# A change to a kernel

A Trainium2 kernel in raw Bass for eight cores. Each change is traced through the code before it is run; then its result is given, and at the end why.

## The inputs

The reference program's inputs, by name, type and shape, before any split over the cores:

~~~text
L0_attn_hidden_states: float32 [8, 256, 128]
L0_attn_W_qkv: float32 [2048, 128]
L0_attn_conv_w: float32 [2048, 1, 4]
L0_attn_W_z: float32 [1024, 128]
L0_attn_W_b: float32 [16, 128]
L0_attn_W_a: float32 [16, 128]
L0_attn_dt_bias: float32 [16]
L0_attn_A_log: float32 [16]
L0_attn_norm_weight: float32 [64]
L0_attn_W_out: float32 [128, 1024]
L0_ffn_Win: float32 [128, 64]
L0_ffn_bin_: float32 [64]
L0_ffn_W1: float32 [64, 16]
L0_ffn_b1: float32 [64, 16]
L0_ffn_W2: float32 [64, 16]
L0_ffn_b2: float32 [64]
L0_ffn_Wout: float32 [64, 128]
L0_ffn_bout: float32 [128]
L1_attn_Wq: float32 [16, 128, 64]
L1_attn_Wk: float32 [16, 128, 64]
L1_attn_Wv: float32 [16, 128, 64]
L1_attn_Wp: float32 [1024, 128]
L1_attn_bp: float32 [128]
L1_attn_rel_table: float32 [33, 16]
L1_ffn_Wg: float32 [128, 8]
L1_ffn_We: float32 [8, 128, 128]
L1_ffn_be: float32 [8, 128]
~~~

## The kernel

This version passes the check below. Parts that the changes do not touch are left out, as marked.

~~~python
from contextlib import ExitStack
import concourse.bass as bass
from concourse import mybir
ALU = mybir.AluOpType
ACT = mybir.ActivationFunctionType
F32 = mybir.dt.float32
AX_X, AX_XY = mybir.AxisListType.X, mybir.AxisListType.XY
PART = 128
BANK = 512
TOKENS = 2 * PART
WIDTH = 128
LN_EPS = 1e-5
RMS_EPS = 1e-6
MASKED = -1e30
HEADS, KH, REP, DK, TAPS = 16, 8, 2, 64, 4
KEYS, VALS = KH * DK, HEADS * DK
# ... lines 17 to 22 left out
MIDS, INNER = 64, 16
TILES = MIDS * INNER // PART
AHEADS, AD, MAX_REL = 16, 64, 16
# ... lines 26 to 28 left out
EXPERTS, TOP = 8, 2
TINY = 1e-37
class Banks:
    def __init__(self, nc, ctx):
        self.all = ctx.enter_context(nc.psum_tensor("psum", [PART, 8 * BANK], F32))
# ... lines 34 to 36 left out
        self.products, self.finishes, self.place, self.turn = [0] * 8, [0] * 8, {}, 0
        self.last = [(s, 0) for s in range(8)]
    def take(self, name, finishes=1, at=None, also=(), fills=1):
# ... lines 40 to 44 left out
        self.finishes[s] += finishes
        for x in (s, *also):
            self.last[x] = (s, self.finishes[s])
        self.place[name] = (s, self.products[s], free, self.finishes[s])
        return self.tiles[s]
    def tile(self, name):
        return self.tiles[self.place[name][0]]
    def filled(self, name):
        return self.filled_sem[self.place[name][0]]
    def used(self, name):
        return self.used_sem[self.place[name][0]]
    def free_at(self, name):
        return [(self.used_sem[s], value) for s, value in self.place[name][2]]
    def filled_at(self, name, short=0):
        s, product, _, _ = self.place[name]
        return self.filled_sem[s], product - short
    def used_at(self, name, short=0):
        s, _, _, finishes = self.place[name]
        return self.used_sem[s], finishes - short
class LayerNorm:
    def __init__(self, nc, ctx, name, eps):
        self.nc, self.eps = nc, eps
        def sb(what, n):
            return [ctx.enter_context(nc.sbuf_tensor(f"{name}_{what}{g}", [PART, n], F32)) for g in range(2)]
        self.stats, self.mv, self.rstd = sb("stats", 6), sb("mv", 2), sb("rstd", 1)
# ... lines 70 to 75 left out
    def run_root(self, act, g):
        act.wait_ge(self.moments, 2 * g + 2)
        self.nc.scalar.activation(self.rstd[g][:], self.mv[g][:, 1:2], ACT.Ln, bias=self.eps).then_inc(self.roots, 1)
        act.wait_ge(self.roots, 2 * g + 1)
        self.nc.scalar.activation(self.rstd[g][:], self.rstd[g][:], ACT.Exp, scale=-0.5).then_inc(self.roots, 1)
    def run_output(self, dve, g, dst, src):
        dve.wait_ge(self.moments, 2 * g + 2)
        dve.wait_ge(self.roots, 2 * g + 2)
        return self.nc.vector.tensor_scalar(dst, src, self.mv[g][:, 0:1], self.rstd[g][:], ALU.subtract, ALU.mult)
def heads_of(ap, d=DK):
    return ap.rearrange("p (n d) -> p n d", d=d)
def sandwich(nc, ins, out):
    with ExitStack() as ctx:
        def sb(name, shape):
            return ctx.enter_context(nc.sbuf_tensor(name, shape, F32))
        def sem(name):
            return ctx.enter_context(nc.semaphore(name))
# ... lines 93 to 100 left out
                return flat_part.rearrange("p (a b) -> p a b", b=shape[1])
            return flat_part.rearrange("p (a b c) -> p a b c", b=shape[1], c=shape[2])
        banks = Banks(nc, ctx)
        ident, ones, eps = sb("ident", [PART, PART]), sb("ones", [1, PART]), sb("eps", [PART, 2])
        before = sb("before", [PART, EXPERTS, EXPERTS])
        of_chunk = sb("of_chunk", [PART, 3])
        x_res = sb("x_res", [PART, 2, WIDTH])
# ... lines 108 to 113 stand in the diff
        bout_row, out_bias = sb("bout_row", [1, WIDTH]), sb("out_bias", [1, WIDTH])
        wq, wk, wv = part_of(wqkv, 0, AHEADS * AD), part_of(wqkv, AHEADS * AD, AHEADS * AD), wz
        bp_row = sb("bp_row", [1, WIDTH])
        wg, be_rows = sb("wg", [PART, EXPERTS]), sb("be_rows", [EXPERTS, WIDTH])
        minus_A = sb("minus_A", [PART, 2])
        xn = sb("xn", [PART, 2, WIDTH])
        xnT_pad = sb("xnT_pad", [PART, TAPS - 1 + TOKENS])
        xnT = xnT_pad[:, TAPS - 1:]
        yk_yq = sb("yk_yq", [PART, 8 * TOKENS])
        yk, yq = part_of(yk_yq, 0, KT, TOKENS), part_of(yk_yq, KT * TOKENS, KT, TOKENS)
        lanes_in, soft, beta = sb("lanes_in", [PART, 2, CH]), sb("soft", [PART, 3, CH]), sb("beta", [PART, CH])
        first_decay = sb("first_decay", [PART, 1])
        head_l, edges, others = sb("head", [PART, CH]), sb("edges", [PART, 3, LANES]), sb("others", [PART, 3, LANES])
        head64, tail64, tail_first, span_decay, head_out = (
            sb(n, [PART, LANES]) for n in ("head64", "tail64", "tail_first", "span_decay", "head_out"))
        chunk_tiles, D_tile, BK_tile = (sb(n, [PART, 6144]) for n in ("chunk_tiles", "D", "BK"))
        T_tiles, M_tiles = sb("T_tiles", [PART, 4 * HEADS * PART]), sb("M_tiles", [PART, 2 * HEADS * PART])
# ... lines 131 to 134 left out
        q_taps = [sb("q_tap", [PART, KT, TOKENS])] + [part_of(chunk_tiles, 4096 + n * 1024, KT, TOKENS) for n in range(2)]
# ... lines 136 to 141 left out
        S = [None] + [part_of(T_tiles, 7168 + n % 2 * 512, KT, REP * DK) for n in range(3)]
# ... lines 143 to 146 left out
        V, Z = (sb(n, [PART, SPANS, 512]) for n in ("V", "Z"))
        U = V
        ssq, rms = (sb(n, [PART, SPANS, OWN_HEADS]) for n in ("ssq", "rms"))
        HT = sb("HT", [PART, VT, TOKENS])
        delta = [sb(f"delta{g}", [PART, WIDTH]) for g in range(2)]
        fxn = axn = mxn = [xn[:, g, :] for g in range(2)]
        fxT = axT = mxT = [xnT[:, g * PART:(g + 1) * PART] for g in range(2)]
        hidden = [part_of(T_tiles, (2 + g) * HEADS * PART, TILES, PART) for g in range(2)]
        qT, kT, AV = ([part_of(D_tile, (2 * n + g) * 8 * PART, 8, PART) for g in range(2)] for n in range(3))
        probs = [part_of(yk_yq, i * 2 * TOKENS, 2, TOKENS) for i in range(AHEAD)]
        bias = part_of(BK_tile, 0, AHEADS, TOKENS)
        wp = part_of(BK_tile, AHEADS * TOKENS, AHEADS * AD)
        we = part_of(BK_tile, AHEADS * TOKENS + AHEADS * AD, EXPERTS * WIDTH)
        least = [sb(f"least{i}", [PART, 2]) for i in range(AHEAD)]
        sums, recip = ([sb(f"{n}{g}", [PART, AHEADS]) for g in range(2)] for n in ("sums", "recip"))
        PT = part_of(T_tiles, 0, AHEADS, TOKENS)
        AO, AOT = ([part_of(M_tiles, (2 * n + g) * AHEADS * AD, AHEADS * AD) for g in range(2)] for n in range(2))
        row_max, row_sum = ([sb(f"{n}{g}", [PART, 1]) for g in range(2)] for n in ("row_max", "row_sum"))
        prob, rank, chosen, gates = ([sb(f"{n}{g}", [PART, EXPERTS]) for g in range(2)]
                                     for n in ("prob", "rank", "chosen", "gates"))
        above = [sb(f"above{g}", [PART, EXPERTS, EXPERTS]) for g in range(2)]
        gatesT = [sb(f"gatesT{g}", [EXPERTS, PART]) for g in range(2)]
        mixed = [[sb(f"mixed{g}{i}", [PART, WIDTH]) for i in range(2)] for g in range(2)]
        norm_in, norm_delta, norm_f, norm_fo, norm_a, norm_ao, norm_m, norm_mo = (
# ... lines 171 to 178 stand in the diff
        decay_spread, scanned, edged, total_kept, scales, decays_ready = (
            sem(n) for n in ("decay_spread", "decays_scanned", "edges_turned", "total_kept", "scales_made", "decays_ready"))
        tapped, conv, silu, q_conv, q_silu = sem("tapped"), sem("conv"), sem("silu"), sem("q_conv"), sem("q_silu")
        v_scaled, kk_turned, D_scaled, B_made = sem("v_scaled"), sem("kk_turned"), sem("D_scaled"), sem("B_made")
        head_turned, crossed_keys, head_kept = sem("head_turned"), sem("crossed_keys"), sem("head_kept")
        T_steps, T_turned, halves, inverse, inverse_head, D_turned, queries = (
            sem(n) for n in ("T_steps", "T_turned", "T_halves", "T_whole", "T_head_made", "D_turned", "queries_made"))
        state, state_kept, solved, outputs, gated, squared, summed, rooted, h_ready = (
            sem(n) for n in ("state", "state_kept", "solved", "outputs_summed", "gated", "squared", "summed", "rooted", "h_ready"))
# ... lines 188 to 194 stand in the diff
        stored = sem("stored")
        def half(h):
            return slice(h * BANK, (h + 1) * BANK)
        def head(n):
            return slice(n * DK, (n + 1) * DK)
        def side(s):
            return slice(s * DK, (s + 1) * DK)
# ... lines 202 to 215 left out
        def scale_of(ap, C):
            return ap.rearrange("p (r n C) -> p C n r", r=REP, C=SPANS)[:, C].unsqueeze(3).to_broadcast([PART, KT, REP, DK])
# ... lines 218 to 226 left out
        with nc.Block() as block:
            @block.tensor
            def _(pe):
                banks.take("solve", at=0, also=(1,), fills=0)
                pe.wait_ge(made, 2)
                def begin(name, **how):
                    ps = banks.take(name, **how)
                    for sem_of, value in banks.free_at(name):
                        pe.wait_ge(sem_of, value)
                    return ps
                def transposed(name, src, n=1):
                    ps = begin(name)
# ... lines 239 to 241 left out
                def project(name, col, at):
                    ps = begin(name, at=at)
# ... lines 244 to 248 left out
                ps = begin("xT", at=5)
# ... lines 250 to 254 left out
                pe.wait_ge(in_k, 16)
                for i in range(2):
                    project(f"k{i}", KEYS + 2 * i * PART, 3 + i)
                pe.wait_ge(in_small, 48)
                ps = begin("gates", at=6)
# ... lines 260 to 266 left out
                pe.wait_ge(in_q, 16)
# ... lines 268 to 328 left out
                pe.wait_ge(in_z, 16)
# ... lines 330 to 401 left out
                def from_state(C):
                    ps = begin(f"ts{C}", at=2)
# ... lines 404 to 407 left out
                def to_state(C):
                    ps = begin(f"ds{C}", at=4)
# ... lines 410 to 412 left out
                def outputs_in(C):
                    ps = begin(f"o{C}", at=3)
# ... lines 415 to 453 left out
                def tail_out(g):
                    ps = begin(f"delta{g}")
# ... lines 456 to 462 left out
                ps = begin("ffn_bias")
                pe.wait_ge(in_ffn, 16 * 6)
                nc.tensor.matmul(ps[0:1, 0:WIDTH], b2_col[:], wout_raw[:], start=True, stop=True
                                 ).then_inc(banks.filled("ffn_bias"), 1)
                tail_turn(0)
                tail_out(0)
                def ffn_norm(g):
                    pe.wait_ge(f_normed, g + 1)
# ... lines 471 to 478 stand in the diff
                                                    start=True, stop=True)
                        last.then_inc(banks.filled(f"hid{g}{i}"), 1)
                def ffn_out(g):
                    ps = begin(f"ffn{g}")
                    pe.wait_ge(w2_scaled, 1)
                    pe.wait_ge(bias_row, 1)
                    nc.tensor.matmul(ps[:, 0:WIDTH], ones[:], out_bias[:], start=True, stop=False)
                    for c in range(TILES):
                        if c % 4 == 0:
                            pe.wait_ge(*banks.used_at(f"hid{g}{c // 4}"))
                        last = nc.tensor.matmul(ps[:, 0:WIDTH], hidden[g][:, c, :], w2_out[:, c, :], start=False,
                                                stop=(c == TILES - 1))
                    last.then_inc(banks.filled(f"ffn{g}"), 1)
# ... lines 492 to 494 left out
                def queries_keys(g, i):
                    pe.wait_ge(*banks.used_at(f"aT{g}"))
                    pe.wait_ge(in_attn, 16 * 4)
                    for name, w in (("aq", wq), ("ak", wk)):
                        ps = begin(f"{name}{g}{i}")
# ... lines 500 to 504 left out
                def attn_values(g):
                    for i in range(2):
                        ps = begin(f"av{g}{i}")
                        nc.tensor.matmul(ps[:], axT[g][:], wv[:, half(i)], start=True, stop=True
                                         ).then_inc(banks.filled(f"av{g}{i}"), 1)
                def score_two(g, j):
# ... lines 511 to 514 left out
                    for i in (j, j + 1):
                        begin(f"s{g}{i}")
# ... lines 517 to 526 left out
                def turn(g, j):
                    ps = begin(f"P{g}{j}")
# ... lines 529 to 535 left out
                def values(g, h):
                    ps = begin(f"pv{g}{h}")
# ... lines 538 to 552 left out
                def attn_out(g):
                    pe.wait_ge(in_wp, 16)
                    ps = begin(f"attn{g}")
# ... lines 556 to 561 left out
                    last.then_inc(banks.filled(f"attn{g}"), 1)
# ... lines 563 to 565 left out
                def moe_logits(g):
                    pe.wait_ge(in_moe, 32)
# ... lines 568 to 571 left out
                def moe_experts(g):
                    pe.wait_ge(in_we, 16)
# ... lines 574 to 582 left out
                def moe_shift(g):
                    ps = begin(f"be{g}")
# ... lines 585 to 646 left out
            def _(sp):
                sp.dma_start(x_res[:], ins["x"].rearrange("g p w -> p g w")).then_inc(in_x, 16)
                sp.dma_start(wqkv[:, KEYS:2 * KEYS], ins["wk0"]).then_inc(in_k, 16)
                sp.dma_start(small[:], ins["small"]).then_inc(in_small, 16)
                sp.dma_start(wba[:], ins["wba"]).then_inc(in_small, 16)
                sp.dma_start(dt_A[:], ins["dt_A"]).then_inc(in_small, 16)
                sp.dma_start(wqkv[:, 0:KEYS], ins["wq0"]).then_inc(in_q, 16)
                sp.dma_start(wqkv[:, 2 * KEYS:], ins["wv0"]).then_inc(in_v, 16)
                sp.dma_start(wv_taps.rearrange("p t c -> p (t c)"), ins["v_taps"].rearrange("t c -> (t c)").unsqueeze(0)
                             .to_broadcast([PART, TAPS * VALS])).then_inc(in_taps, 16)
                sp.dma_start(wz[:], ins["wz"]).then_inc(in_z, 16)
                for dst, name in ((ffn_cols, "ffn_cols"), (win_rep, "win_rep"), (w2_out, "wout_rep"), (b2_col, "b2"),
# ... lines 659 to 664 stand in the diff
                sp.dma_start(we[:], ins["we"]).then_inc(in_we, 16)
                sp.dma_start(bias[:], bass.AP(tensor=ins["distance_rows"].tensor, offset=PART - 1,
                                              ap=[[SPAN - 1, PART], [PART * SPAN, AHEADS], [1, TOKENS]])
                             ).then_inc(in_bias, 16)
                sp.wait_ge(*banks.filled_at("q1"))
                sp.wait_ge(v_scaled, TAPS)
                sp.wait_ge(*banks.filled_at("z3"))
                for dst, name in ((wq, "wq"), (wk, "wk"), (wv, "wv"), (bp_row, "bp")):
                    sp.dma_start(dst[:], ins[name]).then_inc(in_attn, 16)
                for g in range(2):
                    sp.wait_ge(res_moe, g + 1)
                    sp.dma_start(out[g * PART:(g + 1) * PART, :], x_res[:, g, :]).then_inc(stored, 16)
                sp.wait_ge(stored, 32)
            @block.gpsimd
            def _(pool):
# ... lines 680 to 694 left out
                nc.gpsimd.tensor_tensor(D_beta[:], D_ch[:], beta[:].unsqueeze(1).to_broadcast([PART, CH, CH]), ALU.mult
# ... lines 696 to 700 left out
                nc.gpsimd.tensor_scalar(tail_first[:], tail_q, first, None, ALU.mult).then_inc(decays_ready, 1)
                pool.wait_ge(total_kept, 3)
                nc.gpsimd.tensor_tensor(tail64[:], tail_q, others[:, 1, :], ALU.mult).then_inc(scales, 1)
                nc.gpsimd.tensor_tensor(head64[:], head_q, others[:, 2, :], ALU.mult).then_inc(scales, 1)
                nc.gpsimd.tensor_tensor(span_decay[:], total_q, others[:, 0, :], ALU.mult).then_inc(scales, 1)
                pool.wait_ge(scales, 3)
                pool.sem_inc(scales, 1)
                pool.wait_ge(in_v, 16)
                pool.wait_ge(in_taps, 16)
                pool.wait_ge(B_made, 1)
                for tap in range(TAPS):
                    nc.gpsimd.tensor_tensor(wv_taps[:, tap, :], wv_taps[:, tap, :], wqkv[:, 2 * KEYS:], ALU.mult
# ... lines 713 to 715 left out
                for back_by in range(1, TAPS):
# ... lines 717 to 719 left out
                    nc.gpsimd.tensor_tensor(dst, dst, q_taps[back_by - 1][:, :, 0:TOKENS - back_by], ALU.add).then_inc(q_conv, 1)
                pool.wait_ge(in_ffn, 16 * 6)
                nc.gpsimd.tensor_tensor(w2_out[:], w2_out[:], ffn_cols[:, 2, :].unsqueeze(2)
                                        .to_broadcast([PART, TILES, WIDTH]), ALU.mult).then_inc(w2_scaled, 1)
# ... lines 724 to 729 left out
                nc.gpsimd.tensor_tensor(D_cross, head_rows, tail_first[:].unsqueeze(2).to_broadcast([PART, LANES, CH]), ALU.mult
# ... lines 731 to 733 left out
                nc.gpsimd.tensor_tensor(kk_cross.rearrange("p (r x) i -> p r x i", r=REP),
                                        kk_kept.unsqueeze(1).to_broadcast([PART, REP, KT * SPANS, CH]),
                                        D_cross.rearrange("p (r x) i -> p r x i", r=REP), ALU.mult).then_inc(crossed_keys, 1)
                def scale_inverse(C):
                    pool.wait_ge(inverse, min(C, 2) + 1)
                    nc.gpsimd.tensor_tensor(by_span(T64_head, C, C + 1)[:, 0], by_span(T64, C, C + 1)[:, 0],
                                            head64[:].rearrange("p (x C) -> p C x", C=SPANS)[:, C].unsqueeze(2)
                                            .to_broadcast([PART, OWN_HEADS, SP]), ALU.mult).then_inc(inverse_head, 1)
                def keep_state(C):
                    pool.wait_ge(state, C)
                    nc.gpsimd.tensor_tensor(S_kept.rearrange("p n (r d) -> p n r d", r=REP), S[C].rearrange("p n (r d) -> p n r d", r=REP),
                                            scale_of(span_decay[:], C), ALU.mult).then_inc(state_kept, 1)
                scale_inverse(1)
                scale_inverse(2)
                keep_state(1)
                scale_inverse(3)
                pool.wait_ge(*banks.used_at("kq"))
                for r in range(REP):
                    at = slice(r * KT * SPANS, (r + 1) * KT * SPANS)
                    pool.wait_ge(D_turned, 1)
                    nc.gpsimd.tensor_tensor(BQ[:, at, 0:CH], kq_kept[:, :, 0:CH], D_rows[:, at, :], ALU.mult).then_inc(queries, 1)
# ... lines 755 to 760 stand in the diff
            @block.scalar
            def _(act):
                act.preload_act_table_set("natural_log_exp_and_others")
                act.wait_ge(made, 1)
                for g in range(2):
                    norm_in.run_root(act, g)
                def evacuate(name, dst, cols=BANK, **how):
                    act.wait_ge(*banks.filled_at(name))
                    nc.scalar.activation(dst, banks.tile(name)[:, 0:cols], ACT.Copy, **how).then_inc(banks.used(name), 1)
                def first_tap(name, y, j, tile):
                    act.wait_ge(*banks.filled_at(name))
                    ps = banks.tile(name)
                    for n in range(2):
                        tap = (tile + n) * TAPS + TAPS - 1
                        last = nc.scalar.activation(y[:, j + n, :], ps[:, n * TOKENS:(n + 1) * TOKENS], ACT.Copy,
                                                    scale=small[:, tap:tap + 1])
                    return last
                evacuate("xT", xnT[:], TOKENS)
                act.wait_ge(in_small, 48)
                nc.scalar.activation(minus_A[:, 0:1], dt_A[:, 1:2], ACT.Exp).then_inc(A_done, 1)
                act.wait_ge(A_done, 1)
                nc.scalar.activation(minus_A[:, 1:2], minus_A[:, 0:1], ACT.Copy, scale=-1.0).then_inc(A_done, 1)
# ... lines 783 to 785 left out
                nc.scalar.activation(soft[:, 0, :], lanes_in[:, 0, :], ACT.Abs, bias=dt_A[:, 0:1]).then_inc(gate_steps, 1)
                nc.scalar.activation(soft[:, 1, :], lanes_in[:, 0, :], ACT.Relu, bias=dt_A[:, 0:1]).then_inc(gate_steps, 1)
                act.wait_ge(gate_steps, 1)
                nc.scalar.activation(soft[:, 0, :], soft[:, 0, :], ACT.Exp, scale=-1.0).then_inc(gate_steps, 1)
                nc.scalar.activation(lanes_in[:, 1, :], lanes_in[:, 1, :], ACT.Exp, scale=-1.0).then_inc(beta_steps, 1)
                act.wait_ge(gate_steps, 3)
                nc.scalar.activation(soft[:, 0, :], soft[:, 0, :], ACT.Ln, bias=1.0).then_inc(gate_steps, 1)
# ... lines 793 to 795 left out
                nc.scalar.activation(decay_ch[:, :, 1:CH], soft[:, 2, 1:CH].unsqueeze(1).to_broadcast([PART, CH, CH - 1]),
                                     ACT.Exp, scale=minus_A[:, 1:2]).then_inc(decay_spread, 1)
                nc.scalar.activation(first_decay[:], soft[:, 2, 0:1], ACT.Exp, scale=minus_A[:, 1:2]).then_inc(decay_spread, 1)
# ... lines 799 to 803 left out
                act.wait_ge(*banks.filled_at("total_other"))
                ps = banks.tile("total_other")[:, 0:LANES]
                nc.scalar.activation(others[:, 0, :], ps, ACT.Copy).then_inc(total_kept, 1)
                nc.scalar.activation(others[:, 1, :], ps, ACT.Identity, scale=of_chunk[:, 0:1], bias=of_chunk[:, 1:2]).then_inc(total_kept, 1)
                nc.scalar.activation(others[:, 2, :], ps, ACT.Identity, scale=of_chunk[:, 1:2], bias=of_chunk[:, 0:1]).then_inc(total_kept, 1)
                act.wait_ge(total_kept, 3)
                act.sem_inc(banks.used("total_other"), 1)
                def taps_of_queries(i):
                    act.wait_ge(*banks.filled_at(f"q{i}"))
                    for back_by in range(TAPS):
                        for q in (2 * i, 2 * i + 1):
                            tap, at = q * TAPS + TAPS - 1 - back_by, q % 2 * TOKENS
                            last = nc.scalar.activation((yq if back_by == 0 else q_taps[back_by - 1])[:, q, :],
                                                        banks.tile(f"q{i}")[:, at:at + TOKENS], ACT.Copy, scale=small[:, tap:tap + 1])
                    last.then_inc(banks.used(f"q{i}"), 1)
# ... lines 819 to 824 left out
                def keep_z(C):
                    act.wait_ge(*banks.filled_at(f"z{C}"))
                    nc.scalar.activation(Z[:, C, :], banks.tile(f"z{C}"), ACT.Silu).then_inc(banks.used(f"z{C}"), 1)
                def keep_v(C):
                    act.wait_ge(*banks.filled_at(f"v{C}"))
                    nc.scalar.activation(V[:, C, :], banks.tile(f"v{C}"), ACT.Silu).then_inc(banks.used(f"v{C}"), 1)
                def tail_of_keys(i):
                    act.wait_ge(*banks.filled_at(f"keys{i}"))
                    for C in (2 * i, 2 * i + 1):
                        for n, r in OWN_ORDER:
                            at, x = (C % 2 * KT + n) * DK, lane(r, n, C)
                            last = nc.scalar.activation(K_tail[:, C, own(n, r)], banks.tile(f"keys{i}")[:, at:at + DK],
                                                        ACT.Copy, scale=tail64[:, x:x + 1])
                    last.then_inc(banks.used(f"keys{i}"), 1)
                taps_of_queries(0)
                act.wait_ge(kk_turned, 1)
                nc.scalar.activation(by_pair(kk_kept), slots_of(both(5, 6), CH, CH), ACT.Copy).then_inc(banks.used("kk"), 1)
# ... lines 842 to 855 left out
                act.wait_ge(*banks.filled_at("kq"))
                nc.scalar.activation(by_pair(kq_kept)[:, :, :, 0:CH], slots_of(both(5, 6), 0, CH), ACT.Copy, scale=of_chunk[:, 0:1])
                nc.scalar.activation(by_pair(kq_kept)[:, :, :, CH:SP], slots_of(both(5, 6), CH, CH), ACT.Copy).then_inc(banks.used("kq"), 1)
# ... lines 859 to 862 left out
                def spread_inverse(first, last):
                    act.wait_ge(T_turned, 2)
                    for b in (1, 0):
                        nc.scalar.activation(by_span(T64, first, last)[:, :, :, b * CH:(b + 1) * CH], by_span(TT, first, last),
                                             ACT.Copy, scale=of_chunk[:, b:b + 1]).then_inc(halves, 1)
# ... lines 868 to 881 left out
                def roots(C):
                    act.wait_ge(summed, C + 1)
                    nc.scalar.activation(rms[:, C, :], ssq[:, C, :], ACT.Ln, bias=eps[:, 1:2]).then_inc(rooted, 1)
                    act.wait_ge(rooted, 2 * C + 1)
                    nc.scalar.activation(rms[:, C, :], rms[:, C, :], ACT.Exp, scale=-0.5).then_inc(rooted, 1)
                def keep_turned(C):
                    act.wait_ge(*banks.filled_at(f"hT{C}"))
                    nc.scalar.activation(HT[:, :, span(C)], banks.tile(f"hT{C}").rearrange("p (n t) -> p n t", t=SP), ACT.Copy
                                         ).then_inc(banks.used(f"hT{C}"), 1)
                evacuate("w1", W[1])
# ... lines 892 to 896 left out
                act.wait_ge(in_out, 16)
                nc.scalar.activation(wout[:], wout[:], ACT.Copy, scale=float(DK) ** 0.5).then_inc(scaled, 1)
                act.wait_ge(scaled, 1)
                nc.scalar.activation(wout[:], wout[:], ACT.Copy, scale=small[:, 8 * TAPS:8 * TAPS + 1]
# ... lines 901 to 909 left out
                keep_turned(1)
                roots(2)
                roots(3)
                def tail_turn(g):
                    for C in (2 * g, 2 * g + 1):
                        keep_turned(C)
                def tail_out(g):
                    norm_delta.run_root(act, g)
                def keep_norm(name, g):
                    evacuate(f"{name}{g}", xnT[:, g * PART:(g + 1) * PART], PART)
# ... lines 920 to 929 stand in the diff
                def four(ap):
                    return ap.rearrange("p j n -> p (j n)")
                def queries(g, i):
                    evacuate(f"aq{g}{i}", four(qT[g][:, 4 * i:4 * i + 4, :]), scale=float(AD) ** -0.5)
                def attn_values(g):
                    evacuate(f"av{g}1", four(AV[g][:, 4:8, :]))
                def exps(g, j):
                    act.wait_ge(scored, PAIRS * g + j + 1)
                    for e in range(2):
                        piece = probs[j % AHEAD][:, e, 0:(g + 1) * PART]
                        last = nc.scalar.activation(piece, piece, ACT.Exp, scale=-1.0, bias=least[j % AHEAD][:, e:e + 1],
                                                    accum_out=sums[g][:, pair(j).start + 2 * e:pair(j).start + 2 * e + 1])
                    last.then_inc(exped, 1)
                def keep(g, j):
                    if g == 1 and j == 0:
                        act.wait_ge(*banks.filled_at("pv01"))
                    act.wait_ge(*banks.filled_at(f"P{g}{j}"))
                    cols = slice(0, (g + 1) * PART)
                    nc.scalar.activation(PT[:, pair(j), cols], banks.tile(f"P{g}{j}")[:]
                                         .rearrange("p (e n) -> p e n", e=2)[:, :, cols], ACT.Copy
                                         ).then_inc(banks.used(f"P{g}{j}"), 1)
# ... lines 951 to 953 left out
                    act.wait_ge(*banks.used_at(f"logits{g}"))
                    nc.scalar.activation(prob[g][:], prob[g][:], ACT.Exp).then_inc(m_exped, 1)
                def moe_gates(g):
                    act.wait_ge(*banks.filled_at(f"gT{g}"))
                    nc.scalar.activation(gatesT[g][:], banks.tile(f"gT{g}")[0:EXPERTS, 0:PART], ACT.Copy
                                         ).then_inc(banks.used(f"gT{g}"), 1)
                norm_delta.run_root(act, 0)
                tail_turn(1)
                norm_f.run_root(act, 0)
                keep_norm("fT", 0)
                ffn(0, 0)
                ffn(0, 1)
                norm_delta.run_root(act, 1)
                norm_f.run_root(act, 1)
                norm_fo.run_root(act, 0)
                keep_norm("fT", 1)
                norm_a.run_root(act, 0)
                ffn(1, 0)
                keep_norm("aT", 0)
                ffn(1, 1)
                queries(0, 0)
                norm_fo.run_root(act, 1)
                exps(0, 0)
                exps(0, 1)
                norm_a.run_root(act, 1)
                exps(0, 2)
                queries(0, 1)
                attn_values(0)
                exps(0, 3)
                keep(0, 0)
# ... lines 984 to 1031 left out
            def _(dve):
                T_ch = banks.all[:, 0:2 * BANK].rearrange("p (j i) -> p j i", i=CH)
                nc.vector.memset(T_ch, 0.0).then_inc(T_steps, 1)
                dve.wait_ge(in_x, 16)
# ... lines 1036 to 1040 left out
                nc.vector.tensor_reduce(of_chunk[:, 0:2], ident[:].rearrange("p (s b t) -> p b s t", s=SIDES, b=2), AX_XY, ALU.add
                                        ).then_inc(chunk_sums, 1)
                dve.wait_ge(chunk_sums, 1)
                nc.vector.tensor_scalar(of_chunk[:, 2:3], of_chunk[:, 0:1], -1.0, None, ALU.mult).then_inc(masks, 1)
                convs = [0]
                def convolve(name, n, y, j0, tile):
# ... lines 1047 to 1059 left out
                    last.then_inc(banks.used(name), 1)
                convolve("k0", 1, yk, 0, 4)
                dve.wait_ge(*banks.filled_at("gates"))
                nc.vector.transpose(lanes_in[:].rearrange("p n t -> p (n t)"), banks.tile("gates")[:, 0:2 * CH]
                                    ).then_inc(banks.used("gates"), 1)
# ... lines 1065 to 1068 left out
                nc.vector.tensor_tensor(soft[:, 2, :], soft[:, 0, :], soft[:, 1, :], ALU.add).then_inc(softplus, 1)
                dve.wait_ge(beta_steps, 1)
                nc.vector.tensor_scalar(lanes_in[:, 1, :], lanes_in[:, 1, :], 1.0, None, ALU.add).then_inc(gate_steps, 1)
# ... lines 1072 to 1083 left out
                nc.vector.tensor_scalar(head_l[:], D_ch[:, 0, :], first_decay[:], None, ALU.mult).then_inc(scanned, 1)
# ... lines 1085 to 1087 left out
                nc.vector.transpose(edges[:, 2, :], head_l[:, CH - 1:CH].to_broadcast([PART, CH])).then_inc(edged, 1)
                dve.wait_ge(*banks.filled_at("head_other"))
                nc.vector.transpose(blocks_turned(head_rows), banks.tile("head_other")[:, 0:CH].unsqueeze(2).to_broadcast([PART, CH, CH])
                                    ).then_inc(banks.used("head_other"), 1)
                dve.wait_ge(*banks.used_at("head_other"))
                dve.sem_inc(head_turned, 1)
                dve.wait_ge(*banks.filled_at("kk"))
# ... lines 1095 to 1100 left out
                nc.vector.tensor_tensor(B_ch, B_ch, D_beta[:], ALU.mult).then_inc(B_made, 1)
# ... lines 1102 to 1104 left out
                for r in range(CH - 1):
# ... lines 1106 to 1109 left out
                    nc.vector.tensor_tensor(part, B_ch[:, r, r + 1:CH].unsqueeze(1).to_broadcast(size),
                                            T_ch[:, 0:r + 1, r].unsqueeze(2).to_broadcast(size), ALU.mult).then_inc(T_steps, 1)
# ... lines 1112 to 1117 left out
                nc.vector.transpose(blocks_turned(TT), T_ch.rearrange("p j i -> p i j")).then_inc(banks.used("solve"), 1)
                dve.wait_ge(*banks.used_at("solve"))
                dve.sem_inc(T_turned, 1)
                def join(i, first, last):
                    name = f"cross_out{i}"
                    dve.wait_ge(*banks.filled_at(name))
# ... lines 1124 to 1129 left out
                    added.then_inc(banks.used(name), 1)
# ... lines 1131 to 1137 left out
                def carry(C):
                    name = f"ds{C}"
                    dve.wait_ge(*banks.filled_at(name))
                    sums = banks.tile(name).rearrange("p (n d) -> p n d", d=REP * DK)
                    if C == 0:
                        nc.vector.tensor_copy(S[1], sums).then_inc(banks.used(name), 1)
                    else:
                        dve.wait_ge(state_kept, C)
                        nc.vector.tensor_tensor(S[C + 1], S_kept, sums, ALU.add).then_inc(banks.used(name), 1)
                    dve.wait_ge(*banks.used_at(name))
                    dve.sem_inc(state, 1)
                def solve_span(C):
                    dve.wait_ge(*banks.filled_at(f"ts{C}"))
                    dve.wait_ge(*banks.used_at(f"w{C}"))
                    nc.vector.tensor_tensor(U[:, C, :], W[C], banks.tile(f"ts{C}"), ALU.subtract).then_inc(banks.used(f"ts{C}"), 1)
                    dve.wait_ge(*banks.used_at(f"ts{C}"))
                    dve.sem_inc(solved, 1)
                def scale_queries(C):
                    dve.wait_ge(*banks.filled_at(f"qs{C}"))
                    dve.wait_ge(*banks.used_at("head_out"))
                    nc.vector.tensor_tensor(by_head(QS[C % 2]), by_head(banks.tile(f"qs{C}")), scale_of(head_out[:], C), ALU.mult
                                            ).then_inc(banks.used(f"qs{C}"), 1)
                def gate(C):
                    name = f"o{C}"
                    dve.wait_ge(*banks.filled_at(name))
                    dve.wait_ge(*banks.used_at(f"z{C}"))
                    if C == 0:
                        nc.vector.tensor_tensor(Z[:, C, :], banks.tile(name), Z[:, C, :], ALU.mult).then_inc(banks.used(name), 1)
                        dve.wait_ge(*banks.used_at(name))
                        dve.sem_inc(gated, 1)
                    else:
                        dve.wait_ge(*banks.used_at(f"qs{C}"))
                        nc.vector.tensor_tensor(QS[C % 2], QS[C % 2], banks.tile(name), ALU.add).then_inc(banks.used(name), 1)
                        dve.wait_ge(*banks.used_at(name))
                        nc.vector.tensor_tensor(Z[:, C, :], QS[C % 2], Z[:, C, :], ALU.mult).then_inc(gated, 1)
                def sum_squares(C):
                    dve.wait_ge(squared, C + 1)
                    nc.vector.tensor_reduce(ssq[:, C, :], heads_of(SQ[C]), AX_X, ALU.add).then_inc(summed, 1)
                def scale_heads(C):
                    dve.wait_ge(rooted, 2 * C + 2)
                    nc.vector.tensor_tensor(heads_of(Z[:, C, :]), heads_of(Z[:, C, :]),
                                            rms[:, C, :].unsqueeze(2).to_broadcast([PART, OWN_HEADS, DK]), ALU.mult
                                            ).then_inc(h_ready, 1)
                def add_moments(norm, g, name):
                    dve.wait_ge(*banks.filled_at(name))
                    norm.run_moments(dve, g, banks.tile(name)[:, 0:WIDTH])
                def add_output(norm, g, name, res):
                    norm.run_output(dve, g, delta[g][:], banks.tile(name)[:, 0:WIDTH]).then_inc(banks.used(name), 1)
                    dve.wait_ge(*banks.used_at(name))
                    nc.vector.tensor_tensor(x_res[:, g, :], x_res[:, g, :], delta[g][:], ALU.add).then_inc(res, 1)
# ... lines 1188 to 1190 left out
                nc.vector.scalar_tensor_tensor(D_second, D_rows, of_chunk[:, 1:2], D_cross, ALU.mult, ALU.add).then_inc(D_turned, 1)
# ... lines 1192 to 1209 left out
                dve.wait_ge(*banks.filled_at("ffn_bias"))
                nc.vector.tensor_tensor(out_bias[:], banks.tile("ffn_bias")[0:1, 0:WIDTH], bout_row[:], ALU.add
                                        ).then_inc(banks.used("ffn_bias"), 1)
                dve.wait_ge(*banks.used_at("ffn_bias"))
                dve.sem_inc(bias_row)
# ... lines 1215 to 1219 left out
                def norm_output(norm, g, normed):
                    norm.run_output(dve, g, xn[:, g, :], x_res[:, g, :]).then_inc(normed, 1)
                add_moments(norm_delta, 0, "delta0")
                add_output(norm_delta, 0, "delta0", res_delta)
                norm_moments(norm_f, 0, res_delta)
                norm_output(norm_f, 0, f_normed)
                dve.wait_ge(in_ffn, 16 * 6)
# ... lines 1227 to 1232 stand in the diff
                def keys(g, i):
                    keep(f"ak{g}{i}", kT[g][:, 4 * i:4 * i + 4, :])
                def attn_values(g):
                    keep(f"av{g}0", AV[g][:, 0:4, :])
                def finish(g, j):
                    name, cols = f"s{g}{j}", (g + 1) * PART
                    if g == 0 and j == 0:
                        dve.wait_ge(bias_masked, 1)
                    dve.wait_ge(*banks.filled_at(name))
                    if j >= AHEAD:
                        dve.wait_ge(*banks.filled_at(f"P{g}{j - AHEAD}"))
                    elif g == 1:
                        dve.wait_ge(*banks.filled_at(f"P0{PAIRS - AHEAD + j}"))
                    for e in range(2):
                        last = nc.vector.tensor_tensor_reduce(
                            probs[j % AHEAD][:, e, 0:cols], banks.tile(name)[:, e * TOKENS:e * TOKENS + cols],
                            bias[:, pair(j).start + 2 * e, TOKENS - cols:TOKENS], -1.0, -MASKED, ALU.add, ALU.min,
                            least[j % AHEAD][:, e:e + 1])
                    last.then_inc(banks.used(name), 1)
                    dve.wait_ge(*banks.used_at(name))
                    dve.sem_inc(scored)
                def normalise(g, h):
# ... lines 1255 to 1259 left out
                    dve.wait_ge(*banks.filled_at(name))
                    nc.vector.tensor_tensor(heads_of(AO[g][:, half(h)]), heads_of(banks.tile(name)[:]),
                                            recip[g][:, heads].unsqueeze(2).to_broadcast([PART, 8, AD]), ALU.mult
                                            ).then_inc(banks.used(name), 1)
# ... lines 1264 to 1268 left out
                def moe_top(g):
                    logits = banks.tile(f"logits{g}")[:, 0:EXPERTS]
                    dve.wait_ge(*banks.filled_at(f"logits{g}"))
                    step(nc.vector.tensor_reduce(row_max[g][:], logits, AX_X, ALU.max))
                    nc.vector.tensor_scalar(prob[g][:], logits, row_max[g][:], None, ALU.subtract
                                            ).then_inc(banks.used(f"logits{g}"), 1)
                def moe_probs(g):
                    dve.wait_ge(m_exped, g + 1)
                def moe_ranks(g):
                    square = [PART, EXPERTS, EXPERTS]
                    mine, other = prob[g][:].unsqueeze(2).to_broadcast(square), prob[g][:].unsqueeze(1).to_broadcast(square)
# ... lines 1280 to 1282 left out
                    step(nc.vector.tensor_reduce(rank[g][:], above[g][:], AX_X, ALU.add))
                    step(nc.vector.scalar_tensor_tensor(chosen[g][:], rank[g][:], float(TOP), prob[g][:], ALU.is_lt, ALU.mult))
                    step(nc.vector.tensor_reduce(row_sum[g][:], chosen[g][:], AX_X, ALU.add))
                    step(nc.vector.reciprocal(row_sum[g][:], row_sum[g][:]))
                    step(nc.vector.tensor_scalar(gates[g][:], chosen[g][:], row_sum[g][:], None, ALU.mult))
                def moe_mix(g, i):
                    done = 8 * g
                    dve.wait_ge(*banks.filled_at(f"e{g}{i}"))
                    for e in range(4 * i, 4 * i + 4):
                        expert = banks.tile(f"e{g}{i}")[:, (e % 4) * WIDTH:(e % 4 + 1) * WIDTH]
                        dst, share = mixed[g][e % 2][:], gates[g][:, e:e + 1]
                        if e < 2:
                            last = nc.vector.tensor_scalar(dst, expert, share, None, ALU.mult)
                        else:
                            dve.wait_ge(mixing, done + e - 1)
                            last = nc.vector.scalar_tensor_tensor(dst, expert, share, dst, ALU.mult, ALU.add)
                        last.then_inc(mixing, 1)
                    dve.wait_ge(mixing, done + 4 * i + 4)
                    dve.sem_inc(banks.used(f"e{g}{i}"))
                def moe_out(g):
                    dve.wait_ge(*banks.filled_at(f"be{g}"))
                    total = mixed[g][0]
                    nc.vector.tensor_tensor(total[:], total[:], banks.tile(f"be{g}")[:, 0:WIDTH], ALU.add
                                            ).then_inc(banks.used(f"be{g}"), 1)
                    dve.wait_ge(*banks.used_at(f"be{g}"))
                    nc.vector.tensor_tensor(total[:], total[:], mixed[g][1][:], ALU.add).then_inc(delta_out, 1)
                    dve.wait_ge(delta_out, 2 * g + 1)
                    norm_mo.run_moments(dve, g, total[:])
# ... lines 1311 to 1316 stand in the diff
                add_moments(norm_fo, 0, "ffn0")
                norm_output(norm_f, 1, f_normed)
# ... lines 1319 to 1324 stand in the diff
                finish(0, 0)
                finish(0, 1)
                norm_moments(norm_a, 1, res_ffn)
                finish(0, 2)
                norm_output(norm_a, 1, a_normed)
                finish(0, 3)
                keys(0, 1)
# ... lines 1332 to 1367 left out
def laid_out(np, a):
    pre = "L0_attn_"
    def by_half(w):
        return w.reshape(KT, SIDES, REP, -1).transpose(1, 2, 0, 3)
    def by_lane(w):
        return np.broadcast_to(by_half(w)[:, None], (SIDES, 2, REP, KT, SPANS)).reshape(PART)
    def column(w):
        return w.reshape(TILES, PART).T
    wqkv = a[pre + "W_qkv"]
    conv = a[pre + "conv_w"].reshape(-1, TAPS)
    taps = conv[:2 * KEYS].reshape(8, PART, TAPS).transpose(1, 0, 2).reshape(PART, 8 * TAPS)
    norm = np.tile(a[pre + "norm_weight"], 2)[:, None]
    wba = np.stack([by_half(a[pre + "W_a"]), by_half(a[pre + "W_b"])], 1).reshape(2 * HEADS, WIDTH)
    bin_, W1, b1, W2 = (a["L0_ffn_" + n] for n in ("bin_", "W1", "b1", "W2"))
    Wout = a["L0_ffn_Wout"]
    table = a["L1_attn_rel_table"][:MAX_REL + 1].T
    rows = np.concatenate([np.repeat(table[:, :1], TOKENS - 1 - MAX_REL, 1), table, np.zeros_like(table, shape=(AHEADS, PART))], 1)
    said = {
        "wk0": wqkv[KEYS:2 * KEYS].T, "wq0": wqkv[:KEYS].T, "wv0": wqkv[2 * KEYS:].T, "v_taps": conv[2 * KEYS:].T,
        "wz": a[pre + "W_z"].T, "small": np.concatenate([taps, norm], 1), "wba": wba.T,
# ... lines 1388 to 1394 stand in the diff
        "bp": a["L1_attn_bp"][None], "distance_rows": np.tile(rows[:, None, :], (1, PART, 1)),
        "wg": a["L1_ffn_Wg"], "we": a["L1_ffn_We"].transpose(1, 0, 2).reshape(WIDTH, -1), "be": a["L1_ffn_be"],
    }
    for name in ("q", "k", "v"):
        said["w" + name] = a["L1_attn_W" + name].transpose(1, 0, 2).reshape(WIDTH, -1)
    return {name: np.ascontiguousarray(v) for name, v in said.items()}
def build(nc, shapes):
    ins = {name: nc.dram_tensor(f"in_{name}", shape, F32, kind="ExternalInput").ap() for name, shape in shapes.items()}
    out = nc.dram_tensor("result", (TOKENS, WIDTH), F32, kind="ExternalOutput").ap()
    sandwich(nc, ins, out)
def kernel(**inputs):
    import numpy as np
# ... lines 1407 to 1409 left out
    arrays = {name: np.asarray(v) for name, v in inputs.items()}
    x = arrays.pop("L0_attn_hidden_states")
    shared = laid_out(np, arrays)
    per_core = [{"x": np.ascontiguousarray(x[core].reshape(2, PART, WIDTH)), **shared} for core in range(CORES)]
# ... lines 1414 to 1416 left out
    return np.stack([r.results[core]["result"] for core in range(CORES)])
~~~

## The check

Each version is built for the chip and then run in the instruction-level simulator with its race detector on. The run must end, and the outputs must be finite and agree with the reference within bounds. A version can fail by a data race, a semaphore race, a deadlock, NaN or inf, wrong values, a read of memory that it has not written, or a refusal by the build. The simulator fills memory that was never written with NaN and refuses most reads of bytes that still belong to an earlier tile.

## Change 1, to the kernel above

~~~diff
--- before.py
+++ after.py
@@ -108,6 +108,7 @@
         small, dt_A = sb("small", [PART, 8 * TAPS + 1]), sb("dt_A", [PART, 2])
         wqkv, wz, wba = sb("wqkv", [PART, 2 * KEYS + VALS]), sb("wz", [PART, VALS]), sb("wba", [PART, 2 * HEADS])
         wout, win_rep = sb("wout", [PART, VT, WIDTH]), sb("win_rep", [PART, MIDS * INNER])
+        w1_rows = sb("w1_rows", [PART, MIDS * INNER])
         ffn_cols, ffn_shift = sb("ffn_cols", [PART, 4, TILES]), sb("ffn_shift", [PART, TILES])
         w2_out = sb("w2_out", [PART, TILES, WIDTH])
         b2_col, wout_raw = sb("b2_col", [MIDS, 1]), sb("wout_raw", [MIDS, WIDTH])
@@ -171,8 +172,8 @@
             LayerNorm(nc, ctx, n, eps[:, 0:1]) for n in
             ("n_in", "n_delta", "n_ffn", "n_ffn_out", "n_attn", "n_attn_out", "n_moe", "n_moe_out"))
         made = sem("constants_made")
-        in_x, in_small, in_k, in_q, in_v, in_z, in_out, in_ffn, in_attn, in_moe, in_bias, in_wp, in_we, in_taps = (
-            sem(f"in_{n}") for n in ("x", "small", "k", "q", "v", "z", "out", "ffn", "attn", "moe", "bias", "wp", "we", "taps"))
+        in_x, in_small, in_k, in_q, in_v, in_z, in_out, in_ffn, in_attn, in_moe, in_bias, in_wp, in_we, in_taps, in_w1 = (
+            sem(f"in_{n}") for n in ("x", "small", "k", "q", "v", "z", "out", "ffn", "attn", "moe", "bias", "wp", "we", "taps", "w1"))
         normed, chunk_sums, masks = sem("normed"), sem("chunk_sums"), sem("masks_made")
         A_done, lanes, gate_steps, softplus, beta_steps = (
             sem(n) for n in ("A_done", "lanes_in", "gate_steps", "softplus", "beta_steps"))
@@ -188,7 +189,8 @@
         scaled = sem("wout_scaled")
         res_delta, res_ffn, res_attn, res_moe = (sem(n) for n in ("res_delta", "res_ffn", "res_attn", "res_moe"))
         delta_out = sem("delta_out")
-        ffn_prep, w2_scaled, bias_row, f_normed = sem("ffn_prep"), sem("w2_scaled"), sem("bias_row"), sem("f_normed")
+        ffn_prep, w2_scaled, win_scaled, bias_row, f_normed = (
+            sem(n) for n in ("ffn_prep", "w2_scaled", "win_scaled", "bias_row", "f_normed"))
         bias_masked = sem("bias_masked")
         a_normed, scored, exped, recips = sem("a_normed"), sem("scored"), sem("exped"), sem("recips")
         m_normed, gating, m_exped, mixing = sem("m_normed"), sem("gating"), sem("m_exped"), sem("mixing")
@@ -471,8 +473,9 @@
                     transposed(f"fT{g}", fxn[g])
                 def ffn_hidden(g):
                     pe.wait_ge(*banks.used_at(f"fT{g}"))
+                    pe.wait_ge(win_scaled, 1)
                     for i in range(2):
-                        ps = begin(f"hid{g}{i}")
+                        ps = begin(f"hid{g}{i}", finishes=2)
                         for j in range(4):
                             c = (4 * i + j) * PART
                             last = nc.tensor.matmul(ps[:, j * PART:(j + 1) * PART], win_rep[:, c:c + PART], fxT[g][:],
@@ -659,6 +662,7 @@
                                   (wout_raw, "ffn_wout"), (bout_row, "bout")):
                     sp.dma_start(dst[:], ins[name]).then_inc(in_ffn, 16)
                 sp.dma_start(wout[:], ins["wout"]).then_inc(in_out, 16)
+                sp.dma_start(w1_rows[:], ins["w1_row"].to_broadcast([PART, MIDS * INNER])).then_inc(in_w1, 16)
                 for dst, name in ((wg, "wg"), (be_rows, "be")):
                     sp.dma_start(dst[:], ins[name]).then_inc(in_moe, 16)
                 sp.dma_start(wp[:], ins["wp"]).then_inc(in_wp, 16)
@@ -755,6 +759,8 @@
                     pool.wait_ge(D_turned, 2)
                     nc.gpsimd.tensor_tensor(BQ[:, at, CH:SP], kq_kept[:, :, CH:SP], D_second[:, at, :], ALU.mult).then_inc(queries, 1)
                 keep_state(2)
+                pool.wait_ge(in_w1, 16)
+                nc.gpsimd.tensor_tensor(win_rep[:], win_rep[:], w1_rows[:], ALU.mult).then_inc(win_scaled, 1)
                 pool.wait_ge(in_bias, 16)
                 nc.gpsimd.affine_select(bias[:, :, PART:TOKENS], bias[:, :, PART:TOKENS], pattern=[[0, AHEADS], [-1, PART]],
                                         compare_op=ALU.is_ge, fill=MASKED, base=0, channel_multiplier=1).then_inc(bias_masked, 1)
@@ -920,10 +926,10 @@
                 def ffn(g, i):
                     act.wait_ge(ffn_prep, 2)
                     act.wait_ge(*banks.filled_at(f"hid{g}{i}"))
-                    for j in range(4):
+                    for j in range(2):
                         c = 4 * i + j
                         last = nc.scalar.activation(hidden[g][:, c, :], banks.tile(f"hid{g}{i}")[:, j * PART:(j + 1) * PART],
-                                                    ACT.Relu, scale=ffn_cols[:, 0, c:c + 1], bias=ffn_shift[:, c:c + 1])
+                                                    ACT.Relu, bias=ffn_shift[:, c:c + 1])
                     last.then_inc(banks.used(f"hid{g}{i}"), 1)
                 def ffn_add(g):
                     norm_fo.run_root(act, g)
@@ -1227,6 +1233,14 @@
                 nc.vector.tensor_tensor(ffn_shift[:], ffn_cols[:, 3, :], ffn_cols[:, 0, :], ALU.mult).then_inc(ffn_prep, 1)
                 dve.wait_ge(ffn_prep, 1)
                 nc.vector.tensor_tensor(ffn_shift[:], ffn_shift[:], ffn_cols[:, 1, :], ALU.add).then_inc(ffn_prep, 1)
+                def ffn(g, i):
+                    dve.wait_ge(ffn_prep, 2)
+                    dve.wait_ge(*banks.filled_at(f"hid{g}{i}"))
+                    for j in range(2, 4):
+                        c = 4 * i + j
+                        last = nc.vector.tensor_scalar(hidden[g][:, c, :], banks.tile(f"hid{g}{i}")[:, j * PART:(j + 1) * PART],
+                                                       ffn_shift[:, c:c + 1], 0.0, ALU.add, ALU.max)
+                    last.then_inc(banks.used(f"hid{g}{i}"), 1)
                 def keep(name, dst):
                     dve.wait_ge(*banks.filled_at(name))
                     nc.vector.tensor_copy(dst.rearrange("p j n -> p (j n)"), banks.tile(name)[:]).then_inc(banks.used(name), 1)
@@ -1311,6 +1325,8 @@
                     norm_mo.run_output(dve, g, delta[g][:], total[:]).then_inc(delta_out, 1)
                     dve.wait_ge(delta_out, 2 * g + 2)
                     nc.vector.tensor_tensor(x_res[:, g, :], x_res[:, g, :], delta[g][:], ALU.add).then_inc(res_moe, 1)
+                ffn(0, 0)
+                ffn(0, 1)
                 add_moments(norm_delta, 1, "delta1")
                 add_output(norm_delta, 1, "delta1", res_delta)
                 norm_moments(norm_f, 1, res_delta)
@@ -1319,6 +1335,8 @@
                 add_output(norm_fo, 0, "ffn0", res_ffn)
                 norm_moments(norm_a, 0, res_ffn)
                 norm_output(norm_a, 0, a_normed)
+                ffn(1, 0)
+                ffn(1, 1)
                 keys(0, 0)
                 add_moments(norm_fo, 1, "ffn1")
                 add_output(norm_fo, 1, "ffn1", res_ffn)
@@ -1388,7 +1406,7 @@
         "dt_A": np.stack([by_lane(a[pre + "dt_bias"]), by_lane(a[pre + "A_log"])], 1),
         "wout": a[pre + "W_out"].T.reshape(VT, PART, WIDTH).transpose(1, 0, 2),
         "ffn_cols": np.stack([column(W1), column(b1), column(W2), column(np.repeat(bin_, INNER))], 1),
-        "win_rep": np.repeat(a["L0_ffn_Win"], INNER, 1),
+        "w1_row": W1.reshape(1, -1), "win_rep": np.repeat(a["L0_ffn_Win"], INNER, 1),
         "wout_rep": np.repeat(Wout, INNER, 0).reshape(TILES, PART, WIDTH).transpose(1, 0, 2),
         "b2": a["L0_ffn_b2"][:, None], "ffn_wout": Wout, "bout": a["L0_ffn_bout"][None],
         "wp": a["L1_attn_Wp"].reshape(8, PART, WIDTH).transpose(1, 0, 2).reshape(PART, -1),
~~~

### Trace

1. The diff, in order.
 - SBUF: `w1_rows` [128, 1024] F32, 4096 bytes per partition.
 - Semaphores `in_w1` and `win_scaled`.
 - PE: `ffn_hidden` waits `win_scaled` ≥ 1; `hid{g}{i}` banks get `finishes=2`.
 - SP: broadcast DMA of `w1_row` into `w1_rows`.
 - Pool: `win_rep *= w1_rows` after `keep_state(2)`.
 - ACT: `ffn` handles j = 0, 1 only and loses its scale.
 - DVE: new `ffn(g, i)` handles j = 2, 3 by add and max.
 - DVE order: `ffn(0, 0)`, `ffn(0, 1)` before delta1; `ffn(1, 0)`, `ffn(1, 1)` before `keys(0, 0)`.
 - Host: `w1_row = W1.reshape(1, -1)`.

2. Is the space enough? The printed buffers sum to about 200,000 bytes: 73,728 for the three 6144-wide tiles, 32,768 for `T_tiles`, 16,384 each for `M_tiles` and V with Z, 8192 each for `wqkv`, `yk_yq` and `HT`, and smaller ones. With 4096 more this is about 204,000, against about 208 KiB usable. Allocations in the omitted lines are not printed, so an exact total cannot be formed. The printed lines show no overflow.

3. Is the scale folded correctly? Unit u = c*128 + p. `column(W1)[p, c]` is W1 flat at c*128 + p. `win_rep` column u is now multiplied by `w1_rows[:, u]`, which is W1 flat at u in every partition. For c = 0, p = 5 this is unit 5; for c = 4, unit 517; for c = 7, p = 127, unit 1023. The old form was relu(W1*(Win x) + shift), and the new form is relu((W1*Win)x + shift). `ffn_shift` still holds bin*W1 + b1. The algebra agrees.

4. Are the multiplied bytes ready? Pool has passed `pool.wait_ge(in_ffn, 16 * 6)`; six DMAs carry that semaphore, `win_rep` among them. `pool.wait_ge(in_w1, 16)` covers the one new DMA, whose full count of 16 means all data landed. Both inputs and the output are in SBUF, legal for GpSimd. PE reads after `pe.wait_ge(win_scaled, 1)`, incremented on the tensor_tensor itself. This closes.

5. Can the new Pool wait block the machine? `keep_state(2)` needs `state` ≥ 2 from `carry`, which precedes the FFN work. The product needs nothing from PE's FFN part. `affine_select` follows, and `bias_masked` is first needed in `finish(0, 0)`. No cycle arises there.

6. Can the DVE placement block? `ffn(0, 0)` needs `ffn_prep` = 2, incremented earlier on DVE, and hid00 filled. hid00 needs fT0 copied by ACT, which needs `f_normed` = 1, already issued by DVE before this point. ACT reaches `keep_norm("fT", 0)` after `run_root(act, 0)` and `tail_turn(1)`; neither needs a later DVE result of delta1. For g = 1, fT1 needs `norm_output(norm_f, 1)`, ahead of `ffn(1, 0)`. ACT's `ffn(1, 1)` follows aT0, but DVE's `norm_output(norm_a, 0)` precedes its own `ffn(1, 0)`. PE's calling order is left out; the printed waits show no cycle.

7. Do the counts close? For a bank whose used count stands at v, `take` records v+2. ACT adds 1 on its second activation and DVE adds 1 on its second tensor_scalar. PE waits `used_at(f"hid{g}{c // 4}")` = v+2 at c = 0 and c = 4, and the next tenant waits v+2 as well. Neither engine alone reaches it. No printed wait uses v+1, so there is no ambiguous wait.

8. Are the SBUF outputs disjoint? For hid00 ACT writes `hidden[0]` blocks 0 and 1 and DVE writes 2 and 3. For hid01 the blocks are 4, 5 and 6, 7; for hid11 the same in `hidden[1]`. These SBUF writes do not overlap. Older uses of those `T_tiles` bytes are ordered ahead of PE's fill on the printed chain as far as it shows. DVE reads one PSUM tensor and a [P, 1] SBUF scalar, which is legal.

9. What orders the two readers of one PSUM bank? ACT executes `act.wait_ge(*banks.filled_at(f"hid{g}{i}"))`, then reads columns 0:128 and 128:256. DVE executes `dve.wait_ge(*banks.filled_at(f"hid{g}{i}"))`, then reads 256:384 and 384:512. All four reads lie in one 2 KiB bank, over all 128 partitions, hence all four quadrants. Both engines are released by the same increment on PE's last matmul.

10. Could another wait separate them? Within both `ffn` bodies the only other wait is `ffn_prep` ≥ 2, met before hid00 on both. ACT never waits for DVE's share, and DVE never waits for ACT's. With hid00 filled at time t, and both engines standing at their waits, ACT's j = 0 and DVE's j = 2 stream together. For hid01 the same holds. For hid10 ACT arrives after `norm_a.run_root(act, 0)` and DVE after `norm_output(norm_a, 0)`; again only the shared fill gates each.

11. Does disjointness of columns help? The Trainium skill's page "PSUM — Partial Sum Buffer" states that ScalarE read against VectorE read on one bank and quadrant collides even at disjoint columns, with an error and mostly wrong data. Elsewhere the printed code divides such work by bank: `av{g}1` goes to ACT and `av{g}0` to DVE. The old `ffn` had a single reader, so the collision is new.

12. Weighing. Weight folding, semaphore totals, DMA readiness, SBUF slices and queue order close. The open fault is the unordered ACT and DVE access to each `hid` bank, four times over. Whether the race detector counts two reads of disjoint columns as a bank conflict is not shown by the code, and this keeps a pass possible. The forecast is a PSUM bank conflict reported as a data race, first on hid00.

Verdict before the run: it fails with a data race (chance of passing: 40 in 100).

### Result

The version failed with a data race.

~~~text
PsumBankConflict: PSUM bank conflict (core 0): Activation READ(psum) and the earlier DVE READ(psum) both use PSUM bank 3, partitions 0-31, and nothing orders them: the earlier instruction is DVE instruction #140 and engine Activation is only synchronized with DVE instructions through #138.
Prior Instruction I-2086 : DVE TensorScalarPtr out=[dt.float32@T_tiles_set+4480:[[8192, 128], [1, 128]]] in=[dt.float32@psum_set+1920:[[4096, 128], [1, 128]], dt.float32@ffn_shift_set+3:[[8, 128], [1, 1]], 0] op0=AluOpType.add reverse0=False op1=AluOpType.max reverse1=False apply_transpose=False is_tensor_scalar_addr=False is_scalar_tensor_tensor=False is_tensor_tensor_scan=False negate_second_output=False  update:S[bank3_used]++1
Current Instruction I-1576 : ACT Activation wait:S[bank3_filled]>=11 out=[dt.float32@T_tiles_set+4096:[[8192, 128], [1, 128]]] in=[dt.float32@psum_set+1536:[[4096, 128], [1, 128]], dt.float32@ffn_shift_set:[[8, 128], [1, 1]], 1, 0] func=ActivationFunctionType.Relu 
  F
~~~

## Trying a fix

Step 9 found it: bank 3 holds `hid00`; DVE #140 read from column 1920 (j = 3), Activation I-1576 from 1536 (j = 0), and ACT knows DVE only through #138. One reader per bank suffices: ACT takes `hid{g}0`, DVE `hid{g}1`, one finish each, sharing kept for both g.

~~~diff
--- before.py
+++ after.py
@@ -476,5 +476,5 @@
                     pe.wait_ge(win_scaled, 1)
                     for i in range(2):
-                        ps = begin(f"hid{g}{i}", finishes=2)
+                        ps = begin(f"hid{g}{i}")
                         for j in range(4):
                             c = (4 * i + j) * PART
@@ -927,5 +927,5 @@
                     act.wait_ge(ffn_prep, 2)
                     act.wait_ge(*banks.filled_at(f"hid{g}{i}"))
-                    for j in range(2):
+                    for j in range(4):
                         c = 4 * i + j
                         last = nc.scalar.activation(hidden[g][:, c, :], banks.tile(f"hid{g}{i}")[:, j * PART:(j + 1) * PART],
@@ -969,5 +969,4 @@
                 keep_norm("fT", 0)
                 ffn(0, 0)
-                ffn(0, 1)
                 norm_delta.run_root(act, 1)
                 norm_f.run_root(act, 1)
@@ -977,5 +976,4 @@
                 ffn(1, 0)
                 keep_norm("aT", 0)
-                ffn(1, 1)
                 queries(0, 0)
                 norm_fo.run_root(act, 1)
@@ -1237,5 +1235,5 @@
                     dve.wait_ge(ffn_prep, 2)
                     dve.wait_ge(*banks.filled_at(f"hid{g}{i}"))
-                    for j in range(2, 4):
+                    for j in range(4):
                         c = 4 * i + j
                         last = nc.vector.tensor_scalar(hidden[g][:, c, :], banks.tile(f"hid{g}{i}")[:, j * PART:(j + 1) * PART],
@@ -1326,5 +1324,4 @@
                     dve.wait_ge(delta_out, 2 * g + 2)
                     nc.vector.tensor_tensor(x_res[:, g, :], x_res[:, g, :], delta[g][:], ALU.add).then_inc(res_moe, 1)
-                ffn(0, 0)
                 ffn(0, 1)
                 add_moments(norm_delta, 1, "delta1")
@@ -1336,5 +1333,4 @@
                 norm_moments(norm_a, 0, res_ffn)
                 norm_output(norm_a, 0, a_normed)
-                ffn(1, 0)
                 ffn(1, 1)
                 keys(0, 0)
~~~

Each `hid` tile has one reader and one finish, so `used_at` closes. Even if both tiles shared a bank, the second `begin` would wait for the first reader. All eight blocks of `hidden[g]` are still written. DVE gains no wait that the failing version lacked, and ACT loses two. The remaining risk is a fault in left-out lines, such as PE's calling order or older users of `T_tiles`, which the stop at bank 3 hid. Chance of passing: 88 in 100.

The patched version passed the check.

The pass confirms that one reader for each `hid` tile removes the report and that nothing printed deadlocks; the patched version was not run on a chip. The patch cures the fault. It gives up ACT and DVE sharing a single tile. "ACT loses two" counts only fill waits; two repeats of `ffn_prep` ≥ 2 go too, four in all. That a shared bank's "second `begin` would wait" rests on left-out lines of `take`.

## Why change 1 failed

The rule that decides the case is in the Trainium skill's page "PSUM — Partial Sum Buffer": two engines may not access one bank and quadrant at once, reads against reads and disjoint columns included. Before the change ACT alone read each `hid` tile, between PE's fill and the wait for its release. A chip would be harmed when the streams overlap, which is likely as one fill releases both. This kernel was not run on a chip.

The trace in hindsight. Steps 9 to 11 decided the case, and they hold. Step 12's doubt whether two reads of disjoint columns count is settled: the detector reports them. Step 2's space total left allocations open, but both versions were built and ran. Step 6's absence of a cycle leaned on PE's left-out calling order, and step 8 on left-out older uses of `T_tiles`; the pass supports both for the patched version's division of the tiles. The patched version keeps the folded weights, so its pass also supports steps 3 and 4 in the simulator. That `hid01`, `hid10` and `hid11` collide as well was not shown by a run, since the message names one pair of reads.

To carry over. When a PSUM evacuation is divided between ScalarE and VectorE, check that the two shares lie in different banks or quadrants, or that a wait orders one engine's reads after the other's; disjoint columns and a joint release count do not do this.
